# A change to a kernel

A Trainium2 kernel in raw Bass. Each change is traced through the code before it is run; then its result is given, and at the end why.

## The inputs

From the reference program:

~~~python
kernel_name = 'mk_cond_resid_d4_seqx_r8_14c954'
~~~

The reference program's inputs, by name, type and shape:

~~~text
x: float32 [32, 32, 512]
itok_Bx16_0_63: int32 [32, 16]
itok_B_207_1644: int32 [32]
itok_B_2_6: int32 [32]
itok_B_0_23: int32 [32]
itok_B_0_7: int32 [32]
L0_cond_Wq: float32 [4096, 512]
L0_cond_Wk: float32 [1024, 512]
L0_cond_Wv: float32 [1024, 512]
L0_cond_Wo: float32 [512, 4096]
L0_cond_q_norm_w: float32 [128]
L0_cond_k_norm_w: float32 [128]
L0_cond_k_cache: float32 [64, 32, 8, 128]
L0_cond_v_cache: float32 [64, 32, 8, 128]
L1_cond_W_gate: float32 [1376, 512]
L1_cond_W_up: float32 [1376, 512]
L1_cond_W_down: float32 [512, 1376]
L1_cond_A_gate: float32 [1, 16, 16, 512]
L1_cond_B_gate: float32 [1, 16, 1376, 16]
L1_cond_A_up: float32 [1, 16, 16, 512]
L1_cond_B_up: float32 [1, 16, 1376, 16]
L1_cond_A_down: float32 [1, 16, 16, 1376]
L1_cond_B_down: float32 [1, 16, 512, 16]
L2_cond_W: float32 [512, 512]
L2_cond_b: float32 [512]
L2_cond_lora_As: float32 [32, 512, 16]
L2_cond_lora_Bs: float32 [32, 16, 512]
L3_cond_W: float32 [512, 512]
L3_cond_Wr: float32 [8, 512]
L3_cond_A: float32 [8, 16, 512]
L3_cond_B: float32 [8, 512, 16]
~~~

## The kernel

This version passes the check below. Parts that the changes do not touch are left out, as marked.

~~~python
from contextlib import ExitStack
import numpy as np
import concourse.bass as bass
from concourse import mybir
from concourse.alu_op_type import AluOpType as ALU
ACT = mybir.ActivationFunctionType
AX = mybir.AxisListType
F32 = mybir.dt.float32
F32R = mybir.dt.float32r
I32 = mybir.dt.int32
P = 128
B, S, HID = 32, 32, 512
TOK = B * S
TILES = TOK // P
SEQ_PER_TILE = P // S
KT = HID // P
D = 128
HQ, HK = 32, 8
REP = HQ // HK
HALVES = 2
HKH = HK // HALVES
HQH = HQ // HALVES
PAGES, PSIZE, NPP = 64, 32, 16
L = PSIZE * NPP
CHUNKS = L // P
KEYS = L + S
STEPS = HALVES * TILES
PAIRS = SEQ_PER_TILE * HKH
BLOCKS = REP * HKH // 4 + 2
SCALE = 1.0 / float(np.sqrt(D))
ATT_EPS = 1e-6
NEG = -1e30
BIG = 3.0e38
F = 1376
FT = -(-F // P)
FLAST = F - (FT - 1) * P
RANK = 16
SEQ_PER_GROUP = P // RANK
GROUPS = B // SEQ_PER_GROUP
GTOK = TOK // GROUPS
E3 = 8
AR = E3 * RANK + E3
NTOK = 512
PI = 3.14159265358979
PI_SAFE = float(np.nextafter(np.float32(np.pi), np.float32(0)))
# ... lines 46 to 48 left out
ROUND = 12582912.0
C_IDENT = 0
C_KEY = C_IDENT + P
C_FREQ = C_KEY + L
C_STEP = C_FREQ + D // 2
C_OWN = C_STEP + 1
C_EXPERT = C_OWN + GTOK
C_FIRST = C_EXPERT + E3
C_COLS = C_FIRST + E3
# ... lines 58 to 63 left out
        np.arange(0, D, 2, dtype=np.float32) / np.float32(D))).astype(np.float32)
# ... lines 65 to 69 left out
BANK_ORDER = [("block", 0), ("block", 1), ("block", 2), ("turn", 0), ("block", 3), ("turn", 1),
              ("block", 4), ("turn", 2), ("block", 5), ("turn", 3), ("turn", 4), ("out", 0)]
PROLOGUE_USES = 11
SC0 = 512 - L // 2
MM_BANKS = 3
def bank_use(what, n, tile=None, step=None, last=False):
    i = BANK_ORDER.index((what, n))
    if last:
        u = PROLOGUE_USES + len(BANK_ORDER) * (STEPS - 1)
        return u % MM_BANKS, u // MM_BANKS
    if tile is not None and isinstance(tile, int) and tile == 0:
        return i % MM_BANKS, i // MM_BANKS
    if step is None:
        step = tile - 1
    u = PROLOGUE_USES + i
    return u % MM_BANKS, u // MM_BANKS + (len(BANK_ORDER) // MM_BANKS) * step
def block_slots(n):
    return (2 * n, 2 * n + 1)
def turn_slot(m):
    return 2 * m + 5
def build(nc, t):
    with ExitStack() as whole:
        def sem(name):
            return whole.enter_context(nc.semaphore(name))
        def sb(scope, name, shape, dt=F32):
            return scope.enter_context(nc.sbuf_tensor(name, shape, dt))
        def ps(scope, name, shape, dt=F32):
            return scope.enter_context(nc.psum_tensor(name, shape, dt))
# ... lines 98 to 102 left out
        att = ExitStack()
        wqkv = sb(att, "wqkv", [P, BLOCKS, KT, 512])
        wo = sb(att, "wo", [P, HQH, HID])
        xt = sb(att, "xt", [P, KT, P])
        qT = sb(att, "qT", [P, 2, HKH, SEQ_PER_TILE, P])
        kTn = sb(att, "kTn", [P, SEQ_PER_TILE, HKH * S])
        vN = sb(att, "vN", [P, 2, HKH, D])
        kc = sb(att, "kc", [P, 2, NPP + 1, HKH * PSIZE])
        vc = sb(att, "vc", [P, 2, CHUNKS, HKH * D])
        probs = sb(att, "probs", [P, 2, L + P])
        pT = sb(att, "pT", [P, 2, L])
        pT_own = sb(att, "pT_own", [P, SEQ_PER_TILE, 2, P])
        oT = sb(att, "oT", [P, HQH, P])
        mask = sb(att, "mask", [P, 2, KEYS])
        keyno = sb(att, "keyno", [P, L])
        rows = sb(att, "rows", [P, 80])
# ... lines 119 to 123 left out
        table = sb(att, "table", [B, NPP], I32)
        vrow = sb(att, "vrow", [P, HALVES * B, CHUNKS], I32)
        vrow_now = sb(att, "vrow_now", [P, 2, CHUNKS], I32)
        cosq = sb(att, "cosq", [P, TILES, D])
        sinq = sb(att, "sinq", [P, TILES, D])
        cosk = sb(att, "cosk", [P, TILES, D])
        sink = sb(att, "sink", [P, TILES, D])
        tq = sb(att, "tq", [P, 512])
        rc = sb(att, "rc", [P, 512])
        sq = rc
# ... lines 134 to 137 left out
        w_hi = sb(att, "w_hi", [P, 2, 512], F32R)
        w_lo = sb(att, "w_lo", [P, 2, 512], F32R)
        sc = ps(att, "sc", [P, 1024])
        pt_ps = ps(att, "pt_ps", [P, 1024])
        o_ps = ps(att, "o_ps", [P, 512])
        mm = ps(att, "mm", [P, MM_BANKS, 512])
        spare = pT[:, 0, B * CHUNKS:L]
        seqtok_i = spare[:, 0:TILES].bitcast(I32)
        pos = spare[:, TILES:2 * TILES]
        freq = spare[:, 16:16 + D // 2]
        step_ = spare[:, 80:81]
        wq_row, wk_row = spare[:, 81:81 + D], spare[:, 81 + D:81 + 2 * D]
        vpage_i = pT[:, 0, 0:B * CHUNKS].bitcast(I32)
        vpage = pT[:, 1, 0:B * CHUNKS]
        ang, turns, red, trig = tq, rc, rs, qn
        sin_t, cos_t = probs[:, 0, 0:512], probs[:, 1, 0:512]
        att.close()
        rest = ExitStack()
        b_gu = sb(rest, "b_gu", [P, GROUPS, 2, F])
# ... lines 157 to 160 left out
        a_d = sb(rest, "a_d", [P, GROUPS, FT, SEQ_PER_GROUP * RANK])
        w_d = sb(rest, "w_d", [P, FT, HID])
        low = sb(rest, "low", [P, 2, TOK])
        sb(rest, "gap1", [P, 1664])
        a_gu = sb(rest, "a_gu", [P, 2, GROUPS, KT, SEQ_PER_GROUP * RANK])
        a_gu_raw = sb(rest, "a_gu_raw", [P, B, 2, KT * RANK])
        w_f1 = sb(rest, "w_f1", [P, 2, KT, P])
        w_f = (w_f0, w_f1)
        bank = ps(rest, "bank", [P, 8, 512])
        rest.close()
# ... lines 171 to 205 left out
        setup_in = sem("setup_in")
# ... lines 207 to 210 left out
        wo_in = sem("wo_in")
# ... lines 212 to 219 left out
        block_done = sem("block_done")
        xt_hi_made = sem("xt_hi_made")
        xt_lo_made = sem("xt_lo_made")
        w_hi_made = sem("w_hi_made")
        w_lo_made = sem("w_lo_made")
        w_used = sem("w_used")
        squared = sem("squared")
        summed = sem("summed")
        var_made = sem("var_made")
        rstd_made = sem("rstd_made")
        scaled = sem("scaled")
        cos_done = sem("cos_done")
        sin_done = sem("sin_done")
        roped = sem("roped")
        turned = sem("turned")
        turn_read = sem("turn_read")
        own_k_in = sem("own_k_in")
# ... lines 237 to 247 left out
        pool_went_on = sem("pool_went_on")
        pt_read = sem("pt_read")
        pv_done = sem("pv_done")
        o_free = sem("o_free")
        out_done = sem("out_done")
        oT_free = sem("oT_free")
        y_added = sem("y_added")
# ... lines 255 to 261 left out
        agu_in = sem("agu_in")
# ... lines 263 to 296 left out
        def _(sp):
# ... lines 298 to 310 left out
            def gather_when_free(b, half, parity):
                sp.wait_ge(scored, HKH * (B * half + b - 1))
                gather(b, half, parity)
            def adapters(first, count, most):
                _, found = nc.values_load_multi_w_load_instructions(
                    ids[0:1, bass.ds(first, count)], engines=(mybir.EngineType.SP,), min_val=0, max_val=most,
                    skip_runtime_bounds_check_because="adapter numbers are below the adapters' count")
                return found
# ... lines 319 to 344 left out
            for b in range(2):
                gather_when_free(b, 1, b)
            sp.wait_ge(out_done, TILES)
            load_wo(1)
            with sp.Fori(1, B // 2 - 1) as pair:
                for j in range(2):
                    gather_when_free(2 * pair + j, 1, j)
            sp.wait_ge(turned, 5 * STEPS)
            with sp.Fori(0, GROUPS) as g:
                for j, r in enumerate(adapters(g * SEQ_PER_GROUP, SEQ_PER_GROUP, 15)):
                    sp.dma_start(a_gu_raw[:, bass.ds(g * SEQ_PER_GROUP + j, 1)].rearrange("p o w c -> p (o w c)"),
                                 t["a_gu"][bass.ds(r, 1)].rearrange("o p c -> (o p) c")).then_inc(agu_in, 16)
            for b in range(B - 2, B):
                gather_when_free(b, 1, b % 2)
            def load_f(f, j):
                sp.dma_start(w_f[j][:].rearrange("p w k m -> p (w k m)"),
                             t["w_gu"][bass.ds(f, 1)].rearrange("o p c -> (o p) c")).then_inc(wf_in[j], 16)
            def spread_f(f, j, m):
                sp.dma_start(b_f[:, j, :, :, 0:m].rearrange("p g w m -> p (g w) m"),
                             b_gu[:, :, :, bass.ds(f * P, m)].rearrange("p g w m -> p (g w) m")
                             ).then_inc(bf_in[j], 16)
            sp.wait_ge(block_done, BLOCKS * STEPS)
            load_f(0, 0)
            load_f(1, 1)
            with sp.Fori(0, GROUPS) as g:
                for j, r in enumerate(adapters(g * SEQ_PER_GROUP, SEQ_PER_GROUP, 15)):
                    sp.dma_start(b_gu[RANK * j:RANK * j + RANK, bass.ds(g, 1)].rearrange("p o w f -> p (o w f)"),
                                 t["b_gu"][bass.ds(r, 1)].rearrange("o p c -> (o p) c")).then_inc(bgu_in, 16)
            sp.wait_ge(bgu_in, 16 * B)
            sp.wait_ge(agu_spread, 2 * GROUPS)
            spread_f(0, 0, P)
            spread_f(1, 1, P)
            sp.wait_ge(out_done, STEPS)
            sp.wait_ge(y_added, STEPS)
            sp.wait_ge(o_free, STEPS * PAIRS + 1)
            sp.dma_start(w_d[:], t["w_d"]).then_inc(wd_in, 16)
            def load_a_d(h):
                with sp.Fori(0, GROUPS // 2) as g:
                    for j, r in enumerate(adapters(g * SEQ_PER_GROUP + h * (B // 2), SEQ_PER_GROUP, 15)):
                        sp.dma_start(a_d_raw[:, bass.ds(g * SEQ_PER_GROUP + j, 1)].rearrange("p o c -> p (o c)"),
                                     t["a_d"][bass.ds(r, 1)].rearrange("o p c -> (o p) c")).then_inc(ad_in, 16)
            sp.wait_ge(y_turned, TILES)
            load_a_d(0)
# ... lines 388 to 426 left out
        def _(pe):
            def project_first(n):
# ... lines 429 to 434 left out
                for k in range(KT):
                    last = nc.tensor.matmul(mm[:, b], xt[:, k], wqkv[:, n, k], start=(k == 0), stop=(k == KT - 1))
                last.then_inc(block_done, 1)
            def project(n, part, tile):
                b, before = bank_use("block", n, tile=tile)
                if part == 0:
                    if n == 0:
                        pe.wait_ge(xt_lo_made, tile)
                    pe.wait_ge(bank_free[b], before)
                for k in (2 * part, 2 * part + 1):
                    i = BLOCKS * KT * (tile - 1) + KT * n + k
                    pe.wait_ge(w_hi_made, i + 1)
                    nc.tensor.matmul(mm[:, b], xt_lo[:, k], w_hi[:, k % 2], start=(k == 0), stop=False)
                    nc.tensor.matmul(mm[:, b], xt_hi[:, k], w_hi[:, k % 2], start=False, stop=False)
                    pe.wait_ge(w_lo_made, i + 1)
                    nc.tensor.matmul(mm[:, b], xt_hi[:, k], w_lo[:, k % 2], start=False,
                                     stop=(k == KT - 1)).then_inc(block_done if k == KT - 1 else w_used, 1)
            def turn(m, tile):
                b, before = bank_use("turn", m, tile=tile)
                pe.wait_ge(roped, 5 * tile + m + 1)
                pe.wait_ge(bank_free[b], before)
                for h in range(4):
                    last = nc.tensor.transpose(mm[:, b, h * P:(h + 1) * P], qn[:, h * P:(h + 1) * P], ident[:])
                last.then_inc(turned, 1)
            def scores(s, k, par):
                b, g = k // HKH, k % HKH
                pe.wait_ge(masked, PAIRS * s + k)
                if k == 0:
                    pe.wait_ge(turn_read, 5 * (s + 1))
                if g == 0:
                    pe.wait_ge(k_in[b % 2], 16 * NPP * (2 * s + b // 2 + 1))
                    pe.wait_ge(own_k_in, SEQ_PER_TILE * s + b + 1)
                q = qT[:, par, g, b, :]
                nc.tensor.matmul(sc[:, SC0:512], q, kc[:, b % 2, 0:NPP // 2, PSIZE * g:PSIZE * g + PSIZE],
                                 start=True, stop=True)
                nc.tensor.matmul(sc[:, 512:SC0 + KEYS], q, kc[:, b % 2, NPP // 2:NPP + 1, PSIZE * g:PSIZE * g + PSIZE],
                                 start=True, stop=True).then_inc(scored, 1)
            def turn_probs(s, k):
                pe.wait_ge(normed, PAIRS * s + k + 1)
                pe.wait_ge(pt_read, 2 * (PAIRS * s + k))
                for c in range(CHUNKS):
                    nc.tensor.transpose(pt_ps[:, c * P:(c + 1) * P], probs[:, k % 2, c * P:(c + 1) * P], ident[:])
                c0 = L - S * (k // HKH)
                nc.tensor.transpose(pt_ps[:, L:L + P], probs[:, k % 2, c0:c0 + P], ident[:]).then_inc(probs_turned, 1)
            def values(s, k, par):
# ... lines 480 to 488 left out
                    pe.wait_ge(v_read, s + 1)
                nc.tensor.matmul(o_ps[:, 0:P], vN[:, par, g, :], pT_own[:, b, k % 2, :],
                                 start=False, stop=True).then_inc(pv_done, 1)
            def output(s, half1, last):
                b, before = bank_use("out", 0, step=s, last=last)
                pe.wait_ge(o_free, PAIRS * (s + 1) + 1)
                pe.wait_ge(wo_in, half1)
                pe.wait_ge(bank_free[b], before)
                for h in range(HQH):
                    mmul = nc.tensor.matmul(mm[:, b], oT[:, h, :], wo[:, h, :], start=(h == 0), stop=(h == HQH - 1))
                mmul.then_inc(out_done, 1)
            def step(s, par, last=False):
                for k in range(PAIRS):
                    if not last and k == turn_slot(4):
                        turn(4, s + 1)
                    if not last:
                        for n in range(BLOCKS):
                            if k in block_slots(n):
                                project(n, k - 2 * n, s + 1)
                    if k + 2 < PAIRS:
                        scores(s, k + 2, par)
                    elif not last:
                        scores(s + 1, k + 2 - PAIRS, 1 - par)
                    if not last:
                        for m in range(4):
                            if turn_slot(m) == k:
                                turn(m, s + 1)
                    values(s, k, par)
                    if k + 1 < PAIRS:
                        turn_probs(s, k + 1)
                    elif not last:
                        turn_probs(s + 1, 0)
                output(s, 16 * (1 + s // TILES), last)
            pe.sem_inc(probs_turned, 2)
            pe.wait_ge(ident_in, 16)
            for what, n in BANK_ORDER[:PROLOGUE_USES]:
# ... lines 525 to 654 left out
        def _(act):
# ... lines 656 to 690 left out
            def exps(s, k):
                act.wait_ge(masked, PAIRS * s + k + 1)
                nc.scalar.activation(probs[:, k % 2, 0:KEYS], probs[:, k % 2, 0:KEYS], ACT.Exp, bias=minv[:, k % 2:k % 2 + 1],
                                     scale=-1.0, accum_out=psum_[:, k % 2:k % 2 + 1]).then_inc(exped, 1)
            def read_o(s, k):
                b, g = k // HKH, k % HKH
                act.wait_ge(pv_done, PAIRS * s + k + 1)
                if k == 0:
                    act.wait_ge(oT_free, s + 1)
                nc.scalar.copy(oT[:, REP * g:REP * g + REP, S * b:S * b + S],
                               o_ps[:, 0:P].rearrange("p (h t) -> p h t", h=REP)).then_inc(o_free, 1)
            def read_pt(s, k):
                act.wait_ge(probs_turned, 2 + PAIRS * s + k + 1)
                b = k // HKH
                nc.scalar.copy(pT_own[S * b:S * b + S, b, k % 2, :], pt_ps[S * b:S * b + S, L:L + P]).then_inc(pt_read, 1)
                nc.scalar.copy(pT[:, k % 2], pt_ps[:, 0:L]).then_inc(pt_read, 1)
            def load_xt(tile):
                if isinstance(tile, int) and tile == 1:
                    act.wait_ge(block_done, BLOCKS)
                else:
                    act.wait_ge(xt_lo_made, tile - 1)
                act.dma_start(xt[:], t["xt"][bass.ds(tile % TILES, 1)].rearrange("o p k t -> (o p) k t")
                              ).then_inc(xt_in, 16)
            def split_xt(tile):
                act.wait_ge(xt_in, 16 * (tile + 1))
                act.wait_ge(block_done, BLOCKS * tile)
                nc.scalar.copy(xt_hi[:].rearrange("p k t -> p (k t)"), xt[:].rearrange("p k t -> p (k t)")
                               ).then_inc(xt_hi_made, 1)
            def split_w(part, tile):
                n = part // 2
                if part % 2 == 0:
                    act.wait_ge(w_in[n], 16 * (1 + tile // TILES))
                for k in (2 * (part % 2), 2 * (part % 2) + 1):
                    used = (KT - 1) * (BLOCKS * (tile - 1) + n)
                    if k == 1:
                        act.wait_ge(block_done, BLOCKS * tile + n)
                    elif k >= 2:
                        act.wait_ge(w_used, used + k - 1)
                    elif not isinstance(used, int) or used > 0:
                        act.wait_ge(w_used, used)
                    nc.scalar.copy(w_hi[:, k % 2], wqkv[:, n, k]).then_inc(w_hi_made, 1)
            def step(s, par, last=False, load=True):
                for k in range(PAIRS):
                    if not last and k + 1 < 2 * BLOCKS:
                        split_w(k + 1, s + 1)
                    if load and k == 13:
                        split_w(0, s + 2)
                    if load and k == 15:
                        split_xt(s + 2)
                    if not last and k == turn_slot(4):
                        read_turned(4, s + 1, 1 - par)
                    if not last:
                        for n in range(BLOCKS):
                            if k == block_slots(n)[1]:
                                if n < 5:
                                    square(n, s + 1)
                                else:
                                    read_v(s + 1, 1 - par)
                    if k in (2, 6):
                        place_own_keys(s, 2 + k // 6)
                    if k in (13, 15) and not last:
                        place_own_keys(s + 1, k // 15)
                    if k + 2 < PAIRS:
                        exps(s, k + 2)
                    elif not last:
                        exps(s + 1, k + 2 - PAIRS)
                    read_o(s, k)
                    if k + 1 < PAIRS:
                        read_pt(s, k + 1)
                    elif not last:
                        read_pt(s + 1, 0)
                    if not last:
                        for m in range(4):
                            if turn_slot(m) == k:
                                read_turned(m, s + 1, 1 - par)
                    if k == 12 and load:
                        load_xt(s + 2)
            act.sem_inc(o_free, 1)
            act.sem_inc(oT_free, 1)
            act.dma_start(seqlen_i, t["seqlen"]).then_inc(setup_in, 16)
            act.dma_start(seqtok_i, t["seqtok"]).then_inc(setup_in, 16)
            act.dma_start(spare[:, 16:16 + D // 2 + 1], t["const"][:, C_FREQ:C_FREQ + D // 2 + 1]).then_inc(setup_in, 16)
            act.dma_start(vpage_i, t["vpages"]).then_inc(setup_in, 16)
            act.dma_start(wq_row, t["qnorm"]).then_inc(setup_in, 16)
            act.dma_start(wk_row, t["knorm"]).then_inc(setup_in, 16)
            act.wait_ge(setup_v, 15)
            nc.scalar.activation(sin_t, red[:], ACT.Sin).then_inc(setup_a, 1)
            act.wait_ge(setup_v, 22)
            nc.scalar.activation(cos_t, trig[:], ACT.Sin).then_inc(setup_a, 1)
            act.wait_ge(zeroed, 3)
            act.wait_ge(tables_made, 1)
# ... lines 782 to 827 left out
        def _(dve):
# ... lines 829 to 835 left out
            def scale_rows(n, tile):
# ... lines 837 to 839 left out
                dve.wait_ge(sin_done, i)
                dve.wait_ge(cos_done, i)
                nc.vector.tensor_tensor(tq[:].rearrange("p (h d) -> p h d", h=4),
                                        mm[:, b].rearrange("p (h d) -> p h d", h=4),
                                        rstd.unsqueeze(2).to_broadcast([P, 4, D]), ALU.mult).then_inc(scaled, 1)
                dve.wait_ge(scaled, i + 1)
                dve.sem_inc(bank_free[b], 1)
            def rope_cos(n, tile):
                i = 5 * tile + n
                dve.wait_ge(roped, i)
                tab = (cosq if n < 4 else cosk)[:, bass.ds(tile % TILES, 1), :].to_broadcast([P, 4, D])
                nc.vector.tensor_tensor(rc[:].rearrange("p (h d) -> p h d", h=4),
                                        tq[:].rearrange("p (h d) -> p h d", h=4), tab, ALU.mult).then_inc(cos_done, 1)
            def make_mask(tile, b):
                i = SEQ_PER_TILE * tile + b
                col = seqlen[:, bass.ds((SEQ_PER_TILE * tile + b) % B, 1)]
                nc.vector.tensor_scalar(mask[:, b % 2, 0:L], keyno[:], col, NEG, ALU.is_ge, ALU.mult).then_inc(mask_made, 1)
            def mask_scores(s, k):
                b = k // HKH
                dve.wait_ge(scored, PAIRS * s + k + 1)
                if k % HKH == 0:
                    dve.wait_ge(mask_made, SEQ_PER_TILE * s + b + 1)
                dve.wait_ge(probs_turned, PAIRS * s + k + 1)
                dve.sem_inc(vector_went_on, 1)
                nc.vector.tensor_tensor_reduce(out=probs[:, k % 2, 0:KEYS], in0=sc[:, SC0:SC0 + KEYS], in1=mask[:, b % 2],
                                               scale=-SCALE, scalar=BIG, op0=ALU.add, op1=ALU.min,
                                               accum_out=minv[:, k % 2:k % 2 + 1]).then_inc(masked, 1)
            def norm_probs(s, k):
                dve.wait_ge(exped, PAIRS * s + k + 1)
                nc.vector.reciprocal(rinv[:, k % 2:k % 2 + 1], psum_[:, k % 2:k % 2 + 1]).then_inc(inverted, 1)
                dve.wait_ge(inverted, PAIRS * s + k + 1)
                nc.vector.tensor_scalar(probs[:, k % 2, 0:KEYS], probs[:, k % 2, 0:KEYS], rinv[:, k % 2:k % 2 + 1], None,
                                        ALU.mult).then_inc(normed, 1)
            def add_y(s, last):
                b, _ = bank_use("out", 0, step=s, last=last)
                dve.wait_ge(out_done, s + 1)
                dve.sem_inc(oT_free, 1)
                yt = y[:, bass.ds(s % TILES, 1), :].rearrange("p o h -> p (o h)")
                nc.vector.tensor_tensor(yt, mm[:, b], yt, ALU.add).then_inc(y_added, 1)
                dve.wait_ge(y_added, s + 1)
                dve.sem_inc(bank_free[b], 1)
            def split_xt(tile):
                dve.wait_ge(xt_hi_made, tile)
                nc.vector.tensor_tensor(xt_lo[:].rearrange("p k t -> p (k t)"), xt[:].rearrange("p k t -> p (k t)"),
                                        xt_hi[:].rearrange("p k t -> p (k t)").bitcast(F32), ALU.subtract
                                        ).then_inc(xt_lo_made, 1)
            def split_w(part, h, tile):
                n, k = part // 2, 2 * (part % 2) + h
                i = BLOCKS * KT * (tile - 1) + KT * n + k
                dve.wait_ge(w_hi_made, i + 1)
                nc.vector.tensor_tensor(w_lo[:, k % 2], wqkv[:, n, k], w_hi[:, k % 2].bitcast(F32),
                                        ALU.subtract).then_inc(w_lo_made, 1)
            def split_in_slot(s, k, h, last, load):
                if not last and k + 1 < 2 * BLOCKS:
                    split_w(k + 1, h, s + 1)
                if load and k == 13:
                    split_w(0, h, s + 2)
            def step(s, par, last=False, load=True):
                for k in range(PAIRS):
                    if k + 1 < PAIRS:
                        norm_probs(s, k + 1)
                    elif not last:
                        norm_probs(s + 1, 0)
                    split_in_slot(s, k, 0, last, load)
                    split_in_slot(s, k, 1, last, load)
                    if k + 2 < PAIRS:
                        mask_scores(s, k + 2)
                    elif not last:
                        mask_scores(s + 1, k + 2 - PAIRS)
                    if not last:
                        for n in range(5):
                            if k == 2 * n + 2:
                                scale_rows(n, s + 1)
                    if load and k == 15:
                        split_xt(s + 2)
                    if not last:
                        for n in range(5):
                            if k == 2 * n + 1:
                                norm_rows(n, s + 1)
                            if k == 2 * n + 2:
                                rope_cos(n, s + 1)
                    if (k + 2) % HKH == 0:
                        b = (k + 2) // HKH + 1
                        if b < SEQ_PER_TILE:
                            dve.wait_ge(masked, PAIRS * s + k + 2)
                            make_mask(s, b)
                        elif not last:
                            dve.wait_ge(masked, PAIRS * s + k + 2)
                            make_mask(s + 1, b - SEQ_PER_TILE)
                add_y(s, last)
            n_setup = [0]
            def chain(ins):
                n_setup[0] += 1
                ins.then_inc(setup_v, 1)
                dve.wait_ge(setup_v, n_setup[0])
            dve.wait_ge(setup_in, 16 * 6)
            chain(nc.vector.tensor_copy(vpage, vpage_i))
            chain(nc.vector.tensor_scalar(vpage, vpage, float(PSIZE), step_, ALU.mult, ALU.add))
# ... lines 938 to 959 left out
            reduce_angle(trig, 0.25)
            assert n_setup[0] == 22
            dve.wait_ge(setup_a, 2)
            s3, c3 = (x.rearrange("p (t f) -> p t f", t=TILES) for x in (sin_t, cos_t))
            for ctab, stab, w in ((cosq, sinq, wq_row), (cosk, sink, wk_row)):
                lo = w[:, 0:halfd].unsqueeze(1).to_broadcast([P, TILES, halfd])
                hi = w[:, halfd:D].unsqueeze(1).to_broadcast([P, TILES, halfd])
                chain(nc.vector.tensor_tensor(ctab[:, :, 0:halfd], c3, lo, ALU.mult))
                chain(nc.vector.tensor_tensor(ctab[:, :, halfd:D], c3, hi, ALU.mult))
                chain(nc.vector.scalar_tensor_tensor(out=stab[:, :, 0:halfd], in0=s3, scalar=-1.0, in1=hi,
                                                     op0=ALU.mult, op1=ALU.mult))
                chain(nc.vector.tensor_tensor(stab[:, :, halfd:D], s3, lo, ALU.mult))
            chain(nc.vector.memset(halfs, -0.5))
            dve.sem_inc(tables_made, 1)
            dve.wait_ge(keyno_in, 16)
# ... lines 975 to 1093 left out
        def _(pool):
            def root(i):
                pool.wait_ge(var_made, i + 1)
                nc.gpsimd.tensor_tensor(rstd, var, halfs, ALU.pow).then_inc(rstd_made, 1)
            def rope_sin(n, tile):
                i = 5 * tile + n
                half = D // 2
                pool.wait_ge(scaled, i + 1)
                pool.wait_ge(roped, i)
                pool.sem_inc(pool_went_on, 1)
                stab = sinq if n < 4 else sink
                t3 = tq[:].rearrange("p (h d) -> p h d", h=4)
                r3 = rs[:].rearrange("p (h d) -> p h d", h=4)
                tab = stab[:, bass.ds(tile % TILES, 1), :]
                nc.gpsimd.tensor_tensor(r3[:, :, 0:half], t3[:, :, half:D],
                                        tab[:, :, 0:half].to_broadcast([P, 4, half]), ALU.mult)
                nc.gpsimd.tensor_tensor(r3[:, :, half:D], t3[:, :, 0:half],
                                        tab[:, :, half:D].to_broadcast([P, 4, half]), ALU.mult).then_inc(sin_done, 1)
                pool.wait_ge(sin_done, i + 1)
                pool.wait_ge(cos_done, i + 1)
                pool.wait_ge(turned, i)
                nc.gpsimd.tensor_tensor(qn[:], rc[:], rs[:], ALU.add).then_inc(roped, 1)
            def gather_v(c, parity):
                ready_v(c, parity)
                gather_chunks(parity, range(CHUNKS))
            def gather_chunks(parity, chunks):
                for i in chunks:
                    nc.gpsimd.indirect_dma_start(
                        out=vc[:, parity, i, :], out_offset=None, in_=t["vcache"],
                        in_offset=bass.IndirectOffsetOnAxis(ap=vrow_now[:, parity, i:i + 1].bitcast(mybir.dt.uint32), axis=0)
                    ).then_inc(v_in[parity], 16)
            def ready_v(c, parity):
# ... lines 1126 to 1135 left out
                pool.sem_inc(pool_went_on, 1)
            nc.gpsimd.memset(mask[:, :, L:KEYS], 0.0).then_inc(zeroed, 1)
            nc.gpsimd.memset(probs[:, :, KEYS:L + P], 0.0).then_inc(zeroed, 1)
            nc.gpsimd.memset(pT_own[:], 0.0).then_inc(zeroed, 1)
            pool.wait_ge(vrow_made, 1)
            gather_v(0, 0)
            gather_v(1, 1)
            pool.wait_ge(tables_made, 1)
            for n in range(5):
                root(n)
                rope_sin(n, 0)
            with pool.Fori(1, STEPS) as tile:
                for n in range(5):
                    root(5 * tile + n)
                    if n in (1, 3):
                        ready_v(SEQ_PER_TILE * tile - 2 + n // 2, n // 2)
                        gather_chunks(n // 2, range(CHUNKS // 2))
                    if n in (2, 4):
                        gather_chunks(n // 2 - 1, range(CHUNKS // 2, CHUNKS))
                    rope_sin(n, tile)
                for j in range(2):
                    gather_v(SEQ_PER_TILE * tile + j, j)
            for j in range(2):
                gather_v(HALVES * B - 2 + j, j)
            pool.wait_ge(agu_in, 16 * B)
            for w in range(2):
                for g in range(GROUPS):
                    nc.gpsimd.tensor_copy(*spread_group(a_gu_raw[:, :, w], a_gu[:, w, g], g, KT)).then_inc(agu_spread, 1)
            for h in range(2):
                pool.wait_ge(ad_in, 16 * (B // 2) * (h + 1))
                for g in range(GROUPS // 2):
                    nc.gpsimd.tensor_copy(*spread_group(a_d_raw, a_d[:, h * GROUPS // 2 + g], g, FT)).then_inc(ad_spread, 1)
            pool.wait_ge(a2_in, 16 * B)
            for j in range(2):
                pool.wait_ge(bf_in[j], 16 * ((FT + 1 - j) // 2))
            for g in range(GROUPS):
                nc.gpsimd.tensor_copy(*spread_group(a2_raw, a2[:, g], g, KT)).then_inc(a2_spread, 1)
def kernel(**inputs):
# ... lines 1174 to 1179 left out
    def by_k(w):
        return w.T.reshape(-1, P, w.shape[0]).transpose(1, 0, 2)
    wq, wk, wv, wo = (a["L0_cond_" + n] for n in ("Wq", "Wk", "Wv", "Wo"))
# ... lines 1183 to 1228 left out
    t = {k[3:]: nc.dram_tensor(k, v.shape, _mybir.dt.from_np(v.dtype), kind="ExternalInput").ap()
         for k, v in arrays.items()}
    t["out"] = nc.dram_tensor("out", (P, TILES, HID), F32, kind="ExternalOutput").ap()
# ... lines 1232 to 1235 left out
~~~

## The check

Each version is built for the chip and then run in the instruction-level simulator with its race detector on. The run must end, and the outputs must be finite and agree with the reference within bounds. A version can fail by a data race, a semaphore race, a deadlock, NaN or inf, wrong values, a read of memory that it has not written, or a refusal by the build. The simulator fills memory that was never written with NaN and refuses most reads of bytes that still belong to an earlier tile.

## Change 1, to the kernel above

~~~diff
--- before.py
+++ after.py
@@ -83,6 +83,14 @@
         step = tile - 1
     u = PROLOGUE_USES + i
     return u % MM_BANKS, u // MM_BANKS + (len(BANK_ORDER) // MM_BANKS) * step
+SPLITS = BLOCKS * KT + HQH
+USES = BLOCKS * (KT - 1) + HQH - 1
+def block_split(tile, n, k):
+    return SPLITS * (tile - 1) + KT * n + k
+def head_split(s, h, last):
+    return SPLITS * s + (0 if last else BLOCKS * KT) + h
+def head_uses(s, last):
+    return USES * s + (0 if last else BLOCKS * (KT - 1))
 def block_slots(n):
     return (2 * n, 2 * n + 1)
 def turn_slot(m):
@@ -103,16 +111,15 @@
         att = ExitStack()
         wqkv = sb(att, "wqkv", [P, BLOCKS, KT, 512])
         wo = sb(att, "wo", [P, HQH, HID])
-        xt = sb(att, "xt", [P, KT, P])
         qT = sb(att, "qT", [P, 2, HKH, SEQ_PER_TILE, P])
-        kTn = sb(att, "kTn", [P, SEQ_PER_TILE, HKH * S])
         vN = sb(att, "vN", [P, 2, HKH, D])
         kc = sb(att, "kc", [P, 2, NPP + 1, HKH * PSIZE])
         vc = sb(att, "vc", [P, 2, CHUNKS, HKH * D])
         probs = sb(att, "probs", [P, 2, L + P])
         pT = sb(att, "pT", [P, 2, L])
         pT_own = sb(att, "pT_own", [P, SEQ_PER_TILE, 2, P])
-        oT = sb(att, "oT", [P, HQH, P])
+        oT_hi = sb(att, "oT_hi", [P, HQH, P], F32R)
+        oT_lo = sb(att, "oT_lo", [P, HQH, P], F32R)
         mask = sb(att, "mask", [P, 2, KEYS])
         keyno = sb(att, "keyno", [P, L])
         rows = sb(att, "rows", [P, 80])
@@ -124,10 +131,11 @@
         table = sb(att, "table", [B, NPP], I32)
         vrow = sb(att, "vrow", [P, HALVES * B, CHUNKS], I32)
         vrow_now = sb(att, "vrow_now", [P, 2, CHUNKS], I32)
-        cosq = sb(att, "cosq", [P, TILES, D])
-        sinq = sb(att, "sinq", [P, TILES, D])
-        cosk = sb(att, "cosk", [P, TILES, D])
-        sink = sb(att, "sink", [P, TILES, D])
+        kTn = sb(att, "kTn", [P, SEQ_PER_TILE, HKH * S])
+        xt = sb(att, "xt", [P, KT, P])
+        angles = sb(att, "angles", [P, 2, TILES, D // 2])
+        rope_w = sb(att, "rope_w", [P, 2, 2, D])
+        tab = sb(att, "tab", [P, 2, 2, D])
         tq = sb(att, "tq", [P, 512])
         rc = sb(att, "rc", [P, 512])
         sq = rc
@@ -146,11 +154,10 @@
         pos = spare[:, TILES:2 * TILES]
         freq = spare[:, 16:16 + D // 2]
         step_ = spare[:, 80:81]
-        wq_row, wk_row = spare[:, 81:81 + D], spare[:, 81 + D:81 + 2 * D]
         vpage_i = pT[:, 0, 0:B * CHUNKS].bitcast(I32)
         vpage = pT[:, 1, 0:B * CHUNKS]
         ang, turns, red, trig = tq, rc, rs, qn
-        sin_t, cos_t = probs[:, 0, 0:512], probs[:, 1, 0:512]
+        cos_t, sin_t = (angles[:, i].rearrange("p t f -> p (t f)") for i in range(2))
         att.close()
         rest = ExitStack()
         b_gu = sb(rest, "b_gu", [P, GROUPS, 2, F])
@@ -161,10 +168,10 @@
         a_d = sb(rest, "a_d", [P, GROUPS, FT, SEQ_PER_GROUP * RANK])
         w_d = sb(rest, "w_d", [P, FT, HID])
         low = sb(rest, "low", [P, 2, TOK])
+        w_f1 = sb(rest, "w_f1", [P, 2, KT, P])
         sb(rest, "gap1", [P, 1664])
         a_gu = sb(rest, "a_gu", [P, 2, GROUPS, KT, SEQ_PER_GROUP * RANK])
         a_gu_raw = sb(rest, "a_gu_raw", [P, B, 2, KT * RANK])
-        w_f1 = sb(rest, "w_f1", [P, 2, KT, P])
         w_f = (w_f0, w_f1)
         bank = ps(rest, "bank", [P, 8, 512])
         rest.close()
@@ -228,6 +235,7 @@
         var_made = sem("var_made")
         rstd_made = sem("rstd_made")
         scaled = sem("scaled")
+        tab_made = sem("tab_made")
         cos_done = sem("cos_done")
         sin_done = sem("sin_done")
         roped = sem("roped")
@@ -248,6 +256,7 @@
         pool_went_on = sem("pool_went_on")
         pt_read = sem("pt_read")
         pv_done = sem("pv_done")
+        o_hi_made = sem("o_hi_made")
         o_free = sem("o_free")
         out_done = sem("out_done")
         oT_free = sem("oT_free")
@@ -349,13 +358,15 @@
             with sp.Fori(1, B // 2 - 1) as pair:
                 for j in range(2):
                     gather_when_free(2 * pair + j, 1, j)
+            for b in range(B - 2, B):
+                gather_when_free(b, 1, b % 2)
             sp.wait_ge(turned, 5 * STEPS)
+            sp.wait_ge(own_k_in, SEQ_PER_TILE * STEPS)
+            sp.wait_ge(tab_made, 4 * (STEPS + 1))
             with sp.Fori(0, GROUPS) as g:
                 for j, r in enumerate(adapters(g * SEQ_PER_GROUP, SEQ_PER_GROUP, 15)):
                     sp.dma_start(a_gu_raw[:, bass.ds(g * SEQ_PER_GROUP + j, 1)].rearrange("p o w c -> p (o w c)"),
                                  t["a_gu"][bass.ds(r, 1)].rearrange("o p c -> (o p) c")).then_inc(agu_in, 16)
-            for b in range(B - 2, B):
-                gather_when_free(b, 1, b % 2)
             def load_f(f, j):
                 sp.dma_start(w_f[j][:].rearrange("p w k m -> p (w k m)"),
                              t["w_gu"][bass.ds(f, 1)].rearrange("o p c -> (o p) c")).then_inc(wf_in[j], 16)
@@ -365,18 +376,18 @@
                              ).then_inc(bf_in[j], 16)
             sp.wait_ge(block_done, BLOCKS * STEPS)
             load_f(0, 0)
-            load_f(1, 1)
             with sp.Fori(0, GROUPS) as g:
                 for j, r in enumerate(adapters(g * SEQ_PER_GROUP, SEQ_PER_GROUP, 15)):
                     sp.dma_start(b_gu[RANK * j:RANK * j + RANK, bass.ds(g, 1)].rearrange("p o w f -> p (o w f)"),
                                  t["b_gu"][bass.ds(r, 1)].rearrange("o p c -> (o p) c")).then_inc(bgu_in, 16)
             sp.wait_ge(bgu_in, 16 * B)
+            sp.wait_ge(out_done, STEPS)
+            sp.wait_ge(y_added, STEPS)
+            sp.wait_ge(o_free, STEPS * PAIRS + 1)
+            load_f(1, 1)
             sp.wait_ge(agu_spread, 2 * GROUPS)
             spread_f(0, 0, P)
             spread_f(1, 1, P)
-            sp.wait_ge(out_done, STEPS)
-            sp.wait_ge(y_added, STEPS)
-            sp.wait_ge(o_free, STEPS * PAIRS + 1)
             sp.dma_start(w_d[:], t["w_d"]).then_inc(wd_in, 16)
             def load_a_d(h):
                 with sp.Fori(0, GROUPS // 2) as g:
@@ -442,7 +453,7 @@
                         pe.wait_ge(xt_lo_made, tile)
                     pe.wait_ge(bank_free[b], before)
                 for k in (2 * part, 2 * part + 1):
-                    i = BLOCKS * KT * (tile - 1) + KT * n + k
+                    i = block_split(tile, n, k)
                     pe.wait_ge(w_hi_made, i + 1)
                     nc.tensor.matmul(mm[:, b], xt_lo[:, k], w_hi[:, k % 2], start=(k == 0), stop=False)
                     nc.tensor.matmul(mm[:, b], xt_hi[:, k], w_hi[:, k % 2], start=False, stop=False)
@@ -489,19 +500,24 @@
                     pe.wait_ge(v_read, s + 1)
                 nc.tensor.matmul(o_ps[:, 0:P], vN[:, par, g, :], pT_own[:, b, k % 2, :],
                                  start=False, stop=True).then_inc(pv_done, 1)
-            def output(s, half1, last):
+            def output(s, last):
                 b, before = bank_use("out", 0, step=s, last=last)
-                pe.wait_ge(o_free, PAIRS * (s + 1) + 1)
-                pe.wait_ge(wo_in, half1)
                 pe.wait_ge(bank_free[b], before)
                 for h in range(HQH):
-                    mmul = nc.tensor.matmul(mm[:, b], oT[:, h, :], wo[:, h, :], start=(h == 0), stop=(h == HQH - 1))
-                mmul.then_inc(out_done, 1)
+                    if h % REP == 0:
+                        pe.wait_ge(o_free, PAIRS * (s + 1) - HKH + h // REP + 2)
+                    i = head_split(s, h, last)
+                    pe.wait_ge(w_hi_made, i + 1)
+                    nc.tensor.matmul(mm[:, b], oT_lo[:, h, :], w_hi[:, h % 2], start=(h == 0), stop=False)
+                    nc.tensor.matmul(mm[:, b], oT_hi[:, h, :], w_hi[:, h % 2], start=False, stop=False)
+                    pe.wait_ge(w_lo_made, i + 1)
+                    nc.tensor.matmul(mm[:, b], oT_hi[:, h, :], w_lo[:, h % 2], start=False,
+                                     stop=(h == HQH - 1)).then_inc(out_done if h == HQH - 1 else w_used, 1)
             def step(s, par, last=False):
                 for k in range(PAIRS):
                     if not last and k == turn_slot(4):
                         turn(4, s + 1)
-                    if not last:
+                    if not last and k > 0:
                         for n in range(BLOCKS):
                             if k in block_slots(n):
                                 project(n, k - 2 * n, s + 1)
@@ -509,6 +525,8 @@
                         scores(s, k + 2, par)
                     elif not last:
                         scores(s + 1, k + 2 - PAIRS, 1 - par)
+                    if not last and k == 0:
+                        project(0, 0, s + 1)
                     if not last:
                         for m in range(4):
                             if turn_slot(m) == k:
@@ -518,7 +536,7 @@
                         turn_probs(s, k + 1)
                     elif not last:
                         turn_probs(s + 1, 0)
-                output(s, 16 * (1 + s // TILES), last)
+                output(s, last)
             pe.sem_inc(probs_turned, 2)
             pe.wait_ge(ident_in, 16)
             for what, n in BANK_ORDER[:PROLOGUE_USES]:
@@ -697,8 +715,8 @@
                 act.wait_ge(pv_done, PAIRS * s + k + 1)
                 if k == 0:
                     act.wait_ge(oT_free, s + 1)
-                nc.scalar.copy(oT[:, REP * g:REP * g + REP, S * b:S * b + S],
-                               o_ps[:, 0:P].rearrange("p (h t) -> p h t", h=REP)).then_inc(o_free, 1)
+                nc.scalar.copy(oT_hi[:, REP * g:REP * g + REP, S * b:S * b + S],
+                               o_ps[:, 0:P].rearrange("p (h t) -> p h t", h=REP)).then_inc(o_hi_made, 1)
             def read_pt(s, k):
                 act.wait_ge(probs_turned, 2 + PAIRS * s + k + 1)
                 b = k // HKH
@@ -721,20 +739,31 @@
                 if part % 2 == 0:
                     act.wait_ge(w_in[n], 16 * (1 + tile // TILES))
                 for k in (2 * (part % 2), 2 * (part % 2) + 1):
-                    used = (KT - 1) * (BLOCKS * (tile - 1) + n)
-                    if k == 1:
+                    first = isinstance(tile, int) and tile == 1 and n == 0
+                    if k == 1 and n > 0:
                         act.wait_ge(block_done, BLOCKS * tile + n)
-                    elif k >= 2:
-                        act.wait_ge(w_used, used + k - 1)
-                    elif not isinstance(used, int) or used > 0:
-                        act.wait_ge(w_used, used)
+                    elif k == 1 and not first:
+                        act.wait_ge(out_done, tile - 1)
+                    elif k >= 2 or not first:
+                        act.wait_ge(w_used, USES * (tile - 1) + (KT - 1) * n + max(k - 1, 0))
                     nc.scalar.copy(w_hi[:, k % 2], wqkv[:, n, k]).then_inc(w_hi_made, 1)
+            def split_wo(h, s, last):
+                if h == 0:
+                    act.wait_ge(wo_in, 16 * (1 + s // TILES))
+                if h != 1:
+                    act.wait_ge(w_used, head_uses(s, last) + max(h - 1, 0))
+                elif last:
+                    act.wait_ge(out_done, s)
+                else:
+                    act.wait_ge(block_done, BLOCKS * (s + 2))
+                nc.scalar.copy(w_hi[:, h % 2], wo[:, h]).then_inc(w_hi_made, 1)
             def step(s, par, last=False, load=True):
                 for k in range(PAIRS):
                     if not last and k + 1 < 2 * BLOCKS:
                         split_w(k + 1, s + 1)
-                    if load and k == 13:
-                        split_w(0, s + 2)
+                    if k == 13:
+                        for h in range(2):
+                            split_wo(h, s, last)
                     if load and k == 15:
                         split_xt(s + 2)
                     if not last and k == turn_slot(4):
@@ -765,14 +794,18 @@
                                 read_turned(m, s + 1, 1 - par)
                     if k == 12 and load:
                         load_xt(s + 2)
+                for h in range(2, HQH):
+                    split_wo(h, s, last)
+                if load:
+                    split_w(0, s + 2)
             act.sem_inc(o_free, 1)
             act.sem_inc(oT_free, 1)
             act.dma_start(seqlen_i, t["seqlen"]).then_inc(setup_in, 16)
             act.dma_start(seqtok_i, t["seqtok"]).then_inc(setup_in, 16)
             act.dma_start(spare[:, 16:16 + D // 2 + 1], t["const"][:, C_FREQ:C_FREQ + D // 2 + 1]).then_inc(setup_in, 16)
             act.dma_start(vpage_i, t["vpages"]).then_inc(setup_in, 16)
-            act.dma_start(wq_row, t["qnorm"]).then_inc(setup_in, 16)
-            act.dma_start(wk_row, t["knorm"]).then_inc(setup_in, 16)
+            act.dma_start(rope_w[:, 0, 0, :], t["qnorm"]).then_inc(setup_in, 16)
+            act.dma_start(rope_w[:, 1, 0, :], t["knorm"]).then_inc(setup_in, 16)
             act.wait_ge(setup_v, 15)
             nc.scalar.activation(sin_t, red[:], ACT.Sin).then_inc(setup_a, 1)
             act.wait_ge(setup_v, 22)
@@ -847,9 +880,11 @@
             def rope_cos(n, tile):
                 i = 5 * tile + n
                 dve.wait_ge(roped, i)
-                tab = (cosq if n < 4 else cosk)[:, bass.ds(tile % TILES, 1), :].to_broadcast([P, 4, D])
+                if n == 0:
+                    dve.wait_ge(tab_made, 4 * (tile + 1))
                 nc.vector.tensor_tensor(rc[:].rearrange("p (h d) -> p h d", h=4),
-                                        tq[:].rearrange("p (h d) -> p h d", h=4), tab, ALU.mult).then_inc(cos_done, 1)
+                                        tq[:].rearrange("p (h d) -> p h d", h=4),
+                                        tab[:, n // 4, 0:1, :].to_broadcast([P, 4, D]), ALU.mult).then_inc(cos_done, 1)
             def make_mask(tile, b):
                 i = SEQ_PER_TILE * tile + b
                 col = seqlen[:, bass.ds((SEQ_PER_TILE * tile + b) % B, 1)]
@@ -885,27 +920,39 @@
                                         ).then_inc(xt_lo_made, 1)
             def split_w(part, h, tile):
                 n, k = part // 2, 2 * (part % 2) + h
-                i = BLOCKS * KT * (tile - 1) + KT * n + k
+                i = block_split(tile, n, k)
                 dve.wait_ge(w_hi_made, i + 1)
                 nc.vector.tensor_tensor(w_lo[:, k % 2], wqkv[:, n, k], w_hi[:, k % 2].bitcast(F32),
                                         ALU.subtract).then_inc(w_lo_made, 1)
-            def split_in_slot(s, k, h, last, load):
+            def split_wo(h, s, last):
+                dve.wait_ge(w_hi_made, head_split(s, h, last) + 1)
+                nc.vector.tensor_tensor(w_lo[:, h % 2], wo[:, h], w_hi[:, h % 2].bitcast(F32),
+                                        ALU.subtract).then_inc(w_lo_made, 1)
+            def split_in_slot(s, k, h, last):
                 if not last and k + 1 < 2 * BLOCKS:
                     split_w(k + 1, h, s + 1)
-                if load and k == 13:
-                    split_w(0, h, s + 2)
+                if k == 13:
+                    split_wo(h, s, last)
+            def split_o(s, k):
+                b, g = k // HKH, k % HKH
+                dve.wait_ge(o_hi_made, PAIRS * s + k + 1)
+                heads = (slice(None), slice(REP * g, REP * g + REP), slice(S * b, S * b + S))
+                nc.vector.tensor_tensor(oT_lo[heads], o_ps[:, 0:P].rearrange("p (h t) -> p h t", h=REP),
+                                        oT_hi[heads].bitcast(F32), ALU.subtract).then_inc(o_free, 1)
             def step(s, par, last=False, load=True):
                 for k in range(PAIRS):
+                    if k > 0:
+                        split_o(s, k - 1)
                     if k + 1 < PAIRS:
                         norm_probs(s, k + 1)
                     elif not last:
                         norm_probs(s + 1, 0)
-                    split_in_slot(s, k, 0, last, load)
-                    split_in_slot(s, k, 1, last, load)
+                    split_in_slot(s, k, 0, last)
                     if k + 2 < PAIRS:
                         mask_scores(s, k + 2)
                     elif not last:
                         mask_scores(s + 1, k + 2 - PAIRS)
+                    split_in_slot(s, k, 1, last)
                     if not last:
                         for n in range(5):
                             if k == 2 * n + 2:
@@ -926,6 +973,12 @@
                         elif not last:
                             dve.wait_ge(masked, PAIRS * s + k + 2)
                             make_mask(s + 1, b - SEQ_PER_TILE)
+                split_o(s, PAIRS - 1)
+                for h in range(2, HQH):
+                    split_wo(h, s, last)
+                if load:
+                    for h in range(2):
+                        split_w(0, h, s + 2)
                 add_y(s, last)
             n_setup = [0]
             def chain(ins):
@@ -960,15 +1013,8 @@
             reduce_angle(trig, 0.25)
             assert n_setup[0] == 22
             dve.wait_ge(setup_a, 2)
-            s3, c3 = (x.rearrange("p (t f) -> p t f", t=TILES) for x in (sin_t, cos_t))
-            for ctab, stab, w in ((cosq, sinq, wq_row), (cosk, sink, wk_row)):
-                lo = w[:, 0:halfd].unsqueeze(1).to_broadcast([P, TILES, halfd])
-                hi = w[:, halfd:D].unsqueeze(1).to_broadcast([P, TILES, halfd])
-                chain(nc.vector.tensor_tensor(ctab[:, :, 0:halfd], c3, lo, ALU.mult))
-                chain(nc.vector.tensor_tensor(ctab[:, :, halfd:D], c3, hi, ALU.mult))
-                chain(nc.vector.scalar_tensor_tensor(out=stab[:, :, 0:halfd], in0=s3, scalar=-1.0, in1=hi,
-                                                     op0=ALU.mult, op1=ALU.mult))
-                chain(nc.vector.tensor_tensor(stab[:, :, halfd:D], s3, lo, ALU.mult))
+            chain(nc.vector.tensor_scalar(rope_w[:, :, 1, 0:halfd], rope_w[:, :, 0, halfd:D], -1.0, None, ALU.mult))
+            chain(nc.vector.tensor_copy(rope_w[:, :, 1, halfd:D], rope_w[:, :, 0, 0:halfd]))
             chain(nc.vector.memset(halfs, -0.5))
             dve.sem_inc(tables_made, 1)
             dve.wait_ge(keyno_in, 16)
@@ -1095,20 +1141,31 @@
             def root(i):
                 pool.wait_ge(var_made, i + 1)
                 nc.gpsimd.tensor_tensor(rstd, var, halfs, ALU.pow).then_inc(rstd_made, 1)
+            def make_tab(tile):
+                if not isinstance(tile, int) or tile > 0:
+                    pool.wait_ge(roped, 5 * tile)
+                pool.sem_inc(pool_went_on, 1)
+                for w in range(2):
+                    for c in range(2):
+                        nc.gpsimd.tensor_tensor(tab[:, w, c, :].rearrange("p (h f) -> p h f", h=2),
+                                                angles[:, c, bass.ds(tile % TILES, 1), :].to_broadcast([P, 2, D // 2]),
+                                                rope_w[:, w, c, :].rearrange("p (h f) -> p h f", h=2),
+                                                ALU.mult).then_inc(tab_made, 1)
             def rope_sin(n, tile):
                 i = 5 * tile + n
                 half = D // 2
+                if n == 0:
+                    pool.wait_ge(tab_made, 4 * (tile + 1))
                 pool.wait_ge(scaled, i + 1)
                 pool.wait_ge(roped, i)
                 pool.sem_inc(pool_went_on, 1)
-                stab = sinq if n < 4 else sink
                 t3 = tq[:].rearrange("p (h d) -> p h d", h=4)
                 r3 = rs[:].rearrange("p (h d) -> p h d", h=4)
-                tab = stab[:, bass.ds(tile % TILES, 1), :]
+                stab = tab[:, n // 4, 1:2, :]
                 nc.gpsimd.tensor_tensor(r3[:, :, 0:half], t3[:, :, half:D],
-                                        tab[:, :, 0:half].to_broadcast([P, 4, half]), ALU.mult)
+                                        stab[:, :, 0:half].to_broadcast([P, 4, half]), ALU.mult)
                 nc.gpsimd.tensor_tensor(r3[:, :, half:D], t3[:, :, 0:half],
-                                        tab[:, :, half:D].to_broadcast([P, 4, half]), ALU.mult).then_inc(sin_done, 1)
+                                        stab[:, :, half:D].to_broadcast([P, 4, half]), ALU.mult).then_inc(sin_done, 1)
                 pool.wait_ge(sin_done, i + 1)
                 pool.wait_ge(cos_done, i + 1)
                 pool.wait_ge(turned, i)
@@ -1141,9 +1198,11 @@
             gather_v(0, 0)
             gather_v(1, 1)
             pool.wait_ge(tables_made, 1)
+            make_tab(0)
             for n in range(5):
                 root(n)
                 rope_sin(n, 0)
+            make_tab(1)
             with pool.Fori(1, STEPS) as tile:
                 for n in range(5):
                     root(5 * tile + n)
@@ -1153,6 +1212,7 @@
                     if n in (2, 4):
                         gather_chunks(n // 2 - 1, range(CHUNKS // 2, CHUNKS))
                     rope_sin(n, tile)
+                make_tab(tile + 1)
                 for j in range(2):
                     gather_v(SEQ_PER_TILE * tile + j, j)
             for j in range(2):
~~~

### Trace

1. The diff, hunk by hunk.
 - Split counters: `SPLITS` = 24+16 = 40, `USES` = 18+15 = 33, and three index helpers.
 - SBUF order: `xt` and `kTn` move behind `vrow_now`; `oT` becomes `oT_hi` and `oT_lo` (F32R); four rope tables become `angles`, `rope_w`, `tab`; `sin_t`/`cos_t` move from `probs` to `angles`.
 - Second phase: `w_f1` moves in front of `gap1`, so `a_gu` and `a_gu_raw` start 4096 bytes later.
 - Semaphores `tab_made` and `o_hi_made` are new; `o_free` moves from ScalarE to VectorE.
 - SP: the last gathers come earlier, waits on `own_k_in` and `tab_made` precede the `a_gu_raw` load, and `load_f(1, 1)` goes behind `out_done`.
 - TensorE: `output` does three matmuls per head through `w_hi`/`w_lo`; `project(0, 0)` goes behind `scores` in slot 0.
 - ScalarE and VectorE: `split_wo`, `split_o`, new waits in `split_w`. GpSimd: `make_tab`.

2. Do the split indices agree on three engines? Step s takes tile s+1's blocks at 40s..40s+23 and heads at 40s+24..40s+39; tile s+2 starts at 40(s+1). Step 15 has no blocks, so its heads take 600..615. ScalarE issues parts 1..11 in slots 0..10, heads 0,1 in slot 13, heads 2..15 at the end, then part 0 of tile s+2. VectorE and TensorE follow the same order. They agree.

3. Is a `w_hi` slot free before its rewrite? Its last user is split i-2.
 - `split_w`, k=0 waits `w_used` 33(tile-1)+3n, which is block n-1's k=2, or head 14 for n=0. k=1 waits `block_done` 6·tile+n, or `out_done` tile-1 for n=0. k=2,3 add 1 and 2.
 - `split_wo`: h=0 waits 33s+18 (33s in the last step), h=1 waits `block_done` 6(s+2) or `out_done` s, h=2 waits one more use.
 - The increment sits on the `w_lo` matmul, so it covers the reads of both buffers. This closes for tile 1, a middle tile and step 15.

4. Can the new order lock? In slot 0, `scores(s, 2)` needs `masked` 16s+2, made by VectorE in slot 15 before. Then `project(0, 0)` feeds ScalarE's `split_w(1)`, and VectorE's slot 0 follows. At the end of a step, ScalarE's heads wait on `output`, which waits on `o_free`. For h=0 that is 16(s+1)-4+2: the initial 1 plus pairs 0..12, and pair 12 is g=0, b=3. VectorE gives pair 15 in `split_o(s, PAIRS - 1)` before its splits of heads 2..15. `turn_probs(s + 1, 0)` and `read_pt(s + 1, 0)` come before `output`. No cycle in the printed lines; part of `values` is left out.

5. Is `oT_lo` free for writing? VectorE itself passed `out_done` in `add_y(s-1)` before `split_o(s, 0)`; ScalarE passes `oT_free` s+1. The output is F32R in SBUF and the PSUM input is one tensor, so it meets the Trainium skill's limit of one PSUM tensor input per VectorE instruction. Closed.

6. Are the rope tables right? `rope_w[:, :, 1]` becomes (-hi, lo), and `angles[:, 0]` is cos, as `cos_t` is first. `make_tab(tile)` waits `roped` 5·tile, after every reader of the earlier `tab`. Calls run for tiles 0, 1 and 2..16: 17 calls, `tab_made` 68, equal to the SP wait `4 * (STEPS + 1)`. Closed.

7. Space: `oT` adds 8192 bytes, tables go from 16384 to 8192, and `xt`/`kTn` only move. Net growth is zero.

8. What lies under `a_gu` and `a_gu_raw` now? Bytes from the start of the first phase: `wqkv` 49152, `wo` to 81920, `qT` 98304, `vN` 102400, `kc` 119808, `vc` 136192, `probs` 141312, `pT` 145408, `pT_own` 149504, `oT_hi` 157696, `oT_lo` 165888, `mask` 170240, `keyno` 172288, `rows` 172608. Then come lines 119–123 (h bytes), `table`, `vrow`, `vrow_now` to 173728+h. `kTn` 175776, `xt` 177824, `angles` 181920, `rope_w` 183968, `tab` 186016, `tq` 188064, `rc` 190112. Lines 134 to 137 are left out; `rs`, `qn`, `xt_hi`, `xt_lo` are used with 2048 bytes each, giving 198304. `w_hi` to 202400, `w_lo` to 206496, all plus h.

9. Which bytes of that are dead while step 15 still runs? From `table` through `xt_lo`, about 25.7 KB, where the last uses of `table`, `vrow`, `vrow_now` and `kTn` still fall inside step 15, before `output(15)`. `mask`, both `oT` halves, `probs`, the statistics and, new in this version, `w_hi` and `w_lo` are live until `output(15)`. `a_gu` plus `a_gu_raw` are 16384+16384 = 32768 contiguous bytes. They start at 108032 or later (`b_gu` 44032, `a_d` 22528, `w_d` 22528, `low` 8192, `w_f1` 4096, gap 6656), plus the left-out buffers. So they cannot lie in `wqkv`. Behind `w_lo` they would end near 239264, beyond the 229376 bytes of a partition. Every placement touches a buffer live in step 15.

10. Which one is it? Before the change `a_gu`, `a_gu_raw` and `w_f1` were 36864 bytes, exactly the span from `cosq` (169632+h) to the end of `w_lo`. With `w_f1` moved and the gap unchanged, `a_gu` would begin at `kTn` (173728+h) and end with `rc`, matching the new waits on `own_k_in` and `tab_made`. `a_gu_raw` would then be 190112..206496: `rs`, `qn`, `xt_hi`, `xt_lo`, `w_hi`, `w_lo`. Sequences 16..23 would fall on `w_hi`, 24..31 on `w_lo`. The base offset rests on left-out lines, but step 9 does not need it.

11. Does a wait hold those writes until `output(15)`? Before the load SP has `scored` up to 4·62 = 248, `turned` 80, `own_k_in` 64, `tab_made` 68. `scored` 248 is `scores(15, 7)`, issued in slot 5; `own_k_in` 64 comes from `place_own_keys(15, 3)` in slot 6; `turned` and `tab_made` belong to tile 15, finished in step 14, and the dummy `tab`. None reaches slot 13. In step 15 ScalarE writes `w_hi` from slot 13 (`split_wo(0)`), VectorE writes `w_lo`, and TensorE reads both through head 15. The waits on `out_done`, `y_added` and `o_free` stand after the `a_gu_raw` load, before `load_f(1, 1)`.

12. Does GpSimd order it? It waits `agu_in` 16·32 and copies into `a_gu` at once; `ready_v` is partly left out, but it precedes the copies and does not hold back SP's load. In the old code `turned` 80 implied all projections were done, so `w_hi`/`w_lo` were dead. Using them for `wo` ended that.

13. Other places: `w_f1` now loads after `out_done` 16 and `o_free` 257, covering `oT` and `mask`. `b_gu` follows `block_done` 96, and lies in `wqkv`. `load_wo(1)` waits `out_done` 8, after the last split of the first half. All close.

14. Weighing: counts, slots and lock order close. The adapter load into bytes that step 15 still uses has no wait on its output, so the conflict exists on every schedule, whether or not the values are spoiled. The forecast is a data race between the `a_gu_raw` DMA and the `w_hi`/`w_lo` accesses of the last output projection.

Verdict before the run: it fails with a data race (chance of passing: 10 in 100).

### Result

The version failed with a data race.

~~~text
RaceCondition: Single-core race (core 0)
WRITE(w_hi) without proper synchronization with prior op WRITE(a_gu_raw) that updates agu_in to 240, but this WRITE only waited on agu_in >= 0. The prior op is SDMA packets on HWDGE queue of SP (qSPDynamicHW) engines 0,1,2,3,4,5,6,7,8,9,10,11,12,13,14,15 (#1060 on engine 0).
Prior Instruction I-2040 :  SP DMACopy out=[dt.float32@a_gu_raw_set:R[SP_tmp_2034][[4096, 128], [1, 128]], R64[SP_bcreg0_lo:SP_bcreg0_hi]] in=[dt.float32@in_a_gu_set:R[SP_tmp_2038][[128, 128], [1, 128]], R64[SP_bcreg0_lo:SP_bcreg0_hi]] queue=qSPDynamicHW mode=Copy oob_is_err=True cce_op=AluOpType.bypass single_packet=False ant_dge_precooked=True  update:S[agu_in]+=16
Current Instruction I-7284 : ACT TensorCopy wait:S[w_used]>=495 out=[dt.float32r@w_hi_set:[[1024, 128], [1, 512]]] in=[dt.float32@wo_set:[[8192, 128], [1, 512]]]  update:S[w_hi_made]++1
~~~

## Trying a fix

Steps 9 to 11 found this. I-7284 is `split_wo(0, 15, True)`, since 33·15 = 495; I-2040 loads `a_gu_raw`, and 240 belongs to its `agu_in`. SP must wait for the last output projection before loading; moving the buffers cannot supply that, by step 9.

~~~diff
--- before.py
+++ after.py
@@ -364,4 +364,5 @@
             sp.wait_ge(own_k_in, SEQ_PER_TILE * STEPS)
             sp.wait_ge(tab_made, 4 * (STEPS + 1))
+            sp.wait_ge(out_done, STEPS)
             with sp.Fori(0, GROUPS) as g:
                 for j, r in enumerate(adapters(g * SEQ_PER_GROUP, SEQ_PER_GROUP, 15)):
~~~

`out_done` 16 follows TensorE's last reads, and TensorE waited on every `w_hi_made` and `w_lo_made` before them, so both buffers are dead when the load starts. A lock is unlikely: all gathers and `load_wo(1)` stand earlier in SP's order, and no printed line of step 15 needs the adapters. The risk is a second fault in the last step or in the left-out second phase that the race hid. Chance of passing: 84 in 100.

The patched version passed the check.

The run confirms that holding the load until `out_done` 16 ends the race; the patched version was not run on a chip. The patch cures the fault, but the "must" is too strong: SP could load early if `a_gu_raw` took bytes that step 9 lists as dead, with GpSimd waiting before it writes `a_gu` over live ones. The patch gives up the overlap with step 15, also for `load_f(0, 0)` and `b_gu`, and leaves the later `out_done` wait redundant.

## Why change 1 failed

A load into bytes of an earlier phase has to wait for the last use of those bytes. Before the change `turned` 80 came after the last projection, which was the last use of `w_hi` and `w_lo`, so the same wait protected both. The split output projection made `output(15)` their last use.

A chip could be harmed: by the Trainium skill's architecture overview the engines run independently and unsynchronised access to the same memory is a hazard, so `w_hi` may overwrite adapters not yet copied, or the load may spoil `w_hi` (not run).

The trace in hindsight. The forecast was right, and step 11 decided it. Step 10's "Sequences 16..23 would fall on `w_hi`" stays open: if 240 counts the loads in their order, 240 / 16 gives the fifteenth load, sequence 14, against slot 0. The loads share `agu_in` and run on 16 engines, so the count alone does not name the sequence for certain. Under that reading, and with the trace's other sizes, `a_gu_raw` would start more than 512 and less than 3072 bytes later than 190112, and "`a_gu` would begin at `kTn`" would miss by the same shift. Both readings rest on left-out lines, as step 10 said of its base. The result settles that the load itself, not only the GpSimd copy, meets `w_hi`. The patched version passed without moving a buffer, so the exact base did not matter to the cure.

To carry over. When a change gives a scratch buffer a later use, check every later-phase load placed over its bytes: its waits must cover the new last use, and the waits that covered the old one may not.
